# One GPS graph-transformer layer with edge-masked attention and a selected expert

A Trainium2 kernel in raw Bass, and a series of changes to it. Each change is traced through the code, then its result is given.

The kernel handles 384 rows of width 1024 as `NT` = 3 row tiles, with five engine programs in one `nc.Block()` that are ordered by explicit semaphores. The sync engine loads weight blocks into slots, Activation writes a high part of each, Pool or Vector subtracts to form the low part, and the tensor engine multiplies the parts into PSUM banks, returning a slot through `w_used`. Near the end an expert index is read from `pick_i`, that expert's weights are loaded, and `y_sums` adds its contribution onto the sums already held in the six banks of `E_BANKS`, raising `y_done` once per bank. Vector adds five of those banks into `x_rows` and raises `y_ready`, while Activation copies the bank of tile 0, half 0 into `y_copy` and Pool adds that copy into `x_rows`, raising `y_pooled`. The sync engine issues six stores behind these counts, Activation issues a seventh for the last 64 rows of half 1, and the sync engine ends by waiting for `stored` at 112.

## The inputs

The reference program's inputs, by name, type and shape:

~~~text
x: float32 [384, 1024]
src: int32 [12288]
dst: int32 [12288]
edge_type_5: int32 [12288]
L0_gnn_edge_type_weights: float32 [4]
L0_gnn_wq: float32 [1024, 1024]
L0_gnn_bq: float32 [1024]
L0_gnn_wk: float32 [1024, 1024]
L0_gnn_bk: float32 [1024]
L0_gnn_wv: float32 [1024, 1024]
L0_gnn_bv: float32 [1024]
L0_gnn_wiq: float32 [1024, 1024]
L0_gnn_biq: float32 [1024]
L0_gnn_wik: float32 [1024, 1024]
L0_gnn_bik: float32 [1024]
L0_gnn_wiv: float32 [1024, 1024]
L0_gnn_biv: float32 [1024]
L0_gnn_wo: float32 [1024, 1024]
L0_gnn_bo: float32 [1024]
L0_mix_Wq: float32 [1024, 1024]
L0_mix_bq: float32 [1024]
L0_mix_Wk: float32 [1024, 1024]
L0_mix_bk: float32 [1024]
L0_mix_Wv: float32 [1024, 1024]
L0_mix_bv: float32 [1024]
L0_mix_Wo: float32 [1024, 1024]
L0_mix_bo: float32 [1024]
L0_ffn_base_W: float32 [1024, 1024]
L0_ffn_base_b: float32 [1024]
L0_ffn_disc_mu: float32 [8, 1024]
L0_ffn_disc_sigma: float32 [8, 1024]
L0_ffn_down_W: float32 [8, 1024, 64]
L0_ffn_down_b: float32 [8, 64]
L0_ffn_up_W: float32 [8, 64, 1024]
L0_ffn_up_b: float32 [8, 1024]
L0_ffn_conv_W: float32 [8, 1024, 1024]
L0_ffn_conv_b: float32 [8, 1024]
~~~

## The kernel

This version passes the check below. Parts that the changes do not touch are left out, as marked.

~~~python
from contextlib import ExitStack
import concourse.bass as bass
from concourse import mybir
F32 = mybir.dt.float32
F32R = mybir.dt.float32r
I32 = mybir.dt.int32
U32 = mybir.dt.uint32
ALU = mybir.AluOpType
ACT = mybir.ActivationFunctionType
X = mybir.AxisListType.X
ds = bass.ds
P = 128
N = 384
D = 1024
NT = N // P
KB = D // P
HD = 64
HALF = 512
E = 12288
CH = E // P
CJ = 3
STEPS = CH // CJ
STREAMS = 4
SP_ROWS = P // 2
DEEP = CH // STREAMS
QUARTERS = (1, 2, 3, 0)
DEAD = 262144.0
EXPERTS = 8
R = 64
EPS = 1e-5
SCALE = 1.0 / HD ** 0.5
ABSENT = -1e30
FAINTEST = 1e-30
SLOTS = 3
WARM = 21
FILL = 4
FIRST = 32
QUAD = 32
NQ = P // QUAD
JOBS = 40
SPARE = 4
A_SLOTS = (0, 1, 2, SLOTS + SPARE - 1)
A_USES = [(A_SLOTS[a % 4], a // 4) for a in range(FIRST)]
A_BANKS = (0, 1, 6, 7)
DEPTH = len(A_SLOTS) - 1
def adds(j):
    return j - j // GROUP
def slot_use(r):
    return r % SLOTS, FIRST // 4 + r // SLOTS
V2_JOBS = ((0, 1, 2, 3), (5, 6, 7, 8))
K2_FIRST = 4
GROUP = 4
SHARE = HD // GROUP
def pair_jobs(j):
    first = 9 + 4 * j
    if j == KB - 1:
        return None, first + 1, first, first + 2
    return first, first + 1, first + 2, first + 3
TAIL = [slot_use(JOBS + b) for b in range(23)]
SPARE_FIRST = (0, 0, 0, FIRST // 4)
C_USES = TAIL[:16]
E_USES = [(SLOTS + n, SPARE_FIRST[n]) for n in range(SPARE)] + TAIL[16:20]
V_USES = [(SLOTS + n, SPARE_FIRST[n] + 1) for n in range(SPARE)] + TAIL[20:23] + [(SLOTS, 2)]
BIAS_ROW = 96
def score_bank(h, t):
    return 1 if h and t == NT - 1 else 2 + 3 * h + t
V2_BANKS = ((2, 3, 4), (5, 6, 7))
C_ORDER = (((1, 0), (1, 1), (0, 0), (0, 1), (0, 2), (1, 2), (1, 3), (0, 3)),
           ((1, 0), (1, 1), (1, 2), (1, 3), (0, 0), (0, 1), (0, 2), (0, 3)))
C_BANKS = ((3, 4, 6), (0, 5, 2))
E_BANKS = ((3, 2, 6), (0, 4, 5))
V_BANKS = (1, 7)
LN_BANKS = ((6, 4, 2), (6, 4, 0))
C_ID, C_TRI, C_ONES, C_EIDX, C_ONE, C_ALL = 0, 128, 256, 384, 392, 520
def gps_layer(nc, x, out, weights, conv, down, upT, up_b, down_b, conv_b, disc, bias_cols,
              rows, edge_weights, edge_rows, edge_cols, consts):
    with ExitStack() as ctx:
        def sb(name, shape, dt):
            return ctx.enter_context(nc.sbuf_tensor(name, shape, dt))
        def sem(name):
            return ctx.enter_context(nc.semaphore(name))
        key_dram = nc.dram_tensor("key_dram", [CH, P], F32, kind="Internal").ap()
        turn_dram = [nc.dram_tensor(f"turn{h}", [P, NT * N], F32, kind="Internal").ap() for h in range(2)]
        tables = [nc.dram_tensor(f"table{g}", [N * N, 1], F32, kind="Internal").ap() for g in range(STREAMS)]
# ... lines 85 to 94 left out
        U = sb("U", [P, 6 * D], F32)
# ... lines 96 to 128 left out
        def raw_value(j):
            return v2_rows[:, :, j * P:(j + 1) * P] if j else mix_v.rearrange(rows_of_three, t=NT)
# ... lines 131 to 144 left out
        PS = ctx.enter_context(nc.psum_tensor("PS", [P, 8, HALF], F32))
        raw += [V2[:].rearrange("p k n -> p (k n)")[:, n * D:(n + 1) * D] for n in range(3)]
        raw += [mask[:].rearrange("p t n -> p (t n)")[:, 0:D]]
        for part, k_tile, p_tile in ((w_hi, T1[0], probT[0]), (w_lo, T1[1], probT[1])):
            part += [k_tile[:].rearrange("p k n -> p (k n)")[:, n * D:(n + 1) * D] for n in range(3)]
            part += [p_tile[:].rearrange("p t n -> p (t n)")[:, 0:D]]
        row_bo = Q2[:].rearrange("p k n -> p (k n)")[:, 0:2 * D].rearrange("p (r d) -> p r d", r=2)
        k2f = U[:, NT * D:2 * NT * D]
        blank = Q2[:, 0:NT, :]
        nothing = Q2[:, NT:2 * NT, :]
        bias_rows = k2f[BIAS_ROW:BIAS_ROW + 2, 0:D]
        raw_down = k2f[:, D:D + KB * R].rearrange("p (k r) -> p k r", k=KB)
        raw_up = k2f[:, D + 512:D + 512 + KB * R].rearrange("p (k r) -> p k r", k=KB)
        raw_upb = k2f[:, 2 * D:2 * D + KB]
        raw_downb = k2f[:, 2 * D + 8:2 * D + 9]
        h_low = k2f[:, 2 * D + 16:2 * D + 16 + N]
        h_sum = k2f[:, 2 * D + 400:2 * D + 400 + N]
        y_copy = Q2[:].rearrange("p k n -> p (k n)")[:, 2 * D:2 * D + HALF]
        xn_T = V2[:]
        sq_junk = k2f[:, 2 * D + 16:2 * D + 16 + N]
        sq_junk_act = k2f[:, 2 * D + 400:2 * D + 400 + N]
        t0h = T0[0][:].rearrange("p k n -> p (k n)")
        t0l = T0[1][:].rearrange("p k n -> p (k n)")
        wd = t0h[:, 0:KB * P].rearrange("p (k m) -> p k m", k=KB)
        hT = [t0h[:, D:D + N], t0h[:, D + N:D + 2 * N]]
        aug = [t0l[:, c * D:(c + 1) * D].rearrange("p (k m) -> p k m", k=KB) for c in range(2)]
        pc = [T2[c][:].rearrange("p k n -> p (k n)")[:, 0:D] for c in range(2)]
        disc_in = sb("disc_in", [P, 2, EXPERTS, KB], F32)
        dterm = sb("dterm", [P, 5, EXPERTS, KB], F32)
        moments = sb("moments", [P, 4, KB], F32)
        loss = sb("loss", [P, 5, EXPERTS], F32)
        pick_i = sb("pick_i", [P, 1], I32)
        w_in = [sem(f"w_in{s}") for s in range(SLOTS + SPARE)]
# ... lines 178 to 267 left out
        aug_hi = sem("aug_hi")
        aug_ready = sem("aug_ready")
        aug_zero = sem("aug_zero")
        hdown_done = sem("hdown_done")
        hlow_ready = sem("hlow_ready")
        h_step = sem("h_step")
        hT_hi = sem("hT_hi")
        hT_ready = sem("hT_ready")
        pc_hi = sem("pc_hi")
        base_in = sem("base_in")
        pc_zero = sem("pc_zero")
        bias_hi = sem("bias_hi")
        bias_ready = sem("bias_ready")
        pc_ready = sem("pc_ready")
        y_done = sem("y_done")
        y_copied = sem("y_copied")
        y_pooled = sem("y_pooled")
        y_ready = sem("y_ready")
        stored = sem("stored")
        block = ctx.enter_context(nc.Block())
        @block.sync
        def _(sp):
            def load_weights(slot, use, src):
                sp.wait_ge(lo_ready[slot], use + 1)
                sp.dma_start(raw[slot][:], src).then_inc(w_in[slot], 16)
            for t in range(NT):
                sp.dma_start(x_rows[:, t, 0:HALF], x[t * P:(t + 1) * P, 0:HALF]).then_inc(x_in[t][0], 16)
            sp.wait_ge(x_in[1][0], 16)
            load_weights(*A_USES[0], weights[0])
            sp.wait_ge(x_in[2][0], 16)
            load_weights(*A_USES[1], weights[1])
            sp.dma_start(cst[:, C_TRI:C_ALL], consts[:, C_TRI:C_ALL]).then_inc(cst_in, 16)
# ... lines 300 to 318 left out
            def blocks_out(j, h):
                sp.wait_ge(block_ready, j * 6 + 3 * h + 3)
                if j:
                    sp.wait_ge(turned_in[h], 64 * j)
                sp.dma_start(turn_dram[h], blocks).then_inc(block_out, 16)
            def turned_back(j, h):
                sp.wait_ge(block_out, 16 * (2 * j + h + 1))
                if h and j:
                    sp.wait_ge(pT_ready, 2 * j)
                for c in range(NQ):
                    sp.dma_start(landing[h][c * QUAD:(c + 1) * QUAD, :].rearrange("j (a y) -> j a y", a=NQ),
                                 turn_dram[h].rearrange("(a j) (c y) -> c j a y", a=NQ, c=NQ)[c]
                                 ).then_inc(turned_in[h], 16)
# ... lines 332 to 348 left out
                if 7 <= b < 11:
                    load_weights(*E_USES[(b - 7)], weights[72 + 16 + (b - 7)])
            for e in range(4, 8):
                load_weights(*E_USES[e], weights[72 + 16 + e])
            sp.wait_ge(x2_turned, NT)
            sp.dma_start(bias_rows[0:1, :], rows[2:3, :]).then_inc(base_in, 16)
            sp.wait_ge(idx_ready, 1)
            expert = sp.value_load(pick_i[0:1, 0:1], min_val=0, max_val=EXPERTS - 1)
            sp.dma_start(raw_down, down[ds(expert, 1)].rearrange("a p k r -> (a p) k r")).then_inc(small_in, 16)
            sp.dma_start(raw_up, upT[ds(expert, 1)].rearrange("a p k r -> (a p) k r")).then_inc(small_in, 16)
            sp.dma_start(raw_upb, up_b[ds(expert, 1)].rearrange("a p k -> (a p) k")).then_inc(small_in, 16)
            sp.dma_start(raw_downb[0:R, :], down_b[ds(expert, 1)].rearrange("a r o -> (a r) o")).then_inc(small_in, 16)
            sp.dma_start(bias_rows[1:2, :], conv_b[ds(expert, 1)]).then_inc(convb_in, 16)
            for b, (s, use) in enumerate(V_USES):
                load_weights(s, use, conv[ds(expert * 8 + b, 1)].rearrange("a p n -> (a p) n"))
            def store(t, c):
                sp.dma_start(out[t * P:(t + 1) * P, c], x_rows[:, t, c]).then_inc(stored, 16)
            for t in (1, 2):
                sp.wait_ge(y_ready, t)
                store(t, slice(0, HALF))
            sp.wait_ge(y_pooled, 1)
            store(0, slice(0, HALF))
            for t in range(2):
                sp.wait_ge(y_ready, t + 3)
                store(t, slice(HALF, D))
            sp.wait_ge(y_ready, 5)
            sp.dma_start(out[2 * P:2 * P + SP_ROWS, HALF:D], x_rows[0:SP_ROWS, 2, HALF:D]).then_inc(stored, 16)
            sp.wait_ge(stored, 16 * 7)
        @block.gpsimd
        def _(pool):
            def split_lo(slot, use):
                pool.wait_ge(hi_ready[slot], use + 1)
                pool.tensor_tensor(w_lo[slot][:], raw[slot][:], w_hi[slot][:].bitcast(F32),
                                   ALU.subtract).then_inc(lo_ready[slot], 1)
            pool.dma_start(ew[:], edge_weights.partition_broadcast(P)).then_inc(ew_in, 16)
            given = [(lo_ready[s], 1) for s in range(SLOTS + SPARE)] + [
                (w_used[s], 1) for s in range(SLOTS + SPARE)] + [
                (where_ready, 2), (score_read, 1),
                (mixv_ready, 1), (mix_ready, 1), (o_summed, 1)] + [(b, 1) for b in bank_free]
            for n, (s, k) in enumerate(given):
                pool.memset(tiny[:, n:n + 1], 0.0).then_inc(s, k)
            pool.memset(blank, ABSENT).then_inc(blanked, 1)
            pool.memset(nothing, 0.0).then_inc(blanked, 1)
            pool.wait_ge(blanked, 2)
            pool.wait_ge(w_in[A_USES[0][0]], 16)
            for g in QUARTERS:
                pool.dma_start(tables[g].rearrange("(t p n) o -> p t (n o)", t=NT, p=P),
                               nothing if g else blank).then_inc(scattered[g], 16)
            pool.wait_ge(key_calc, 1)
            pool.dma_start(key_dram, erow[:, 0:P]).then_inc(key_out, 16)
            pool.wait_ge(prep, 7)
            pool.wait_ge(scattered[0], 16)
            pool.dma_start(tables[0][::N + 1, :].rearrange("(t p) o -> p (t o)", p=P),
                           ew[:, 3:4].broadcast_to([P, NT]), allow_slow_non_contiguous=True).then_inc(scattered[0], 16)
            for k in range(CH):
                g = QUARTERS[k % STREAMS]
                pool.wait_ge(where_ready, k // CJ + 3)
                pool.wait_ge(scattered[g], 16 * (k // STREAMS + 1 + (g == 0)))
                pool.indirect_dma_start(
                    tables[g], bass.IndirectOffsetOnAxis(ap=where[:, k:k + 1], axis=0),
                    evalue[:, k:k + 1], None, bounds_check=N * N - 1,
                    oob_is_err=False).then_inc(scattered[g], 16)
            for g, into in [(1, later[0]), (2, later[1]), (3, later[2]), (0, mask[:])]:
                pool.wait_ge(scattered[g], 16 * (DEEP + 1 + (g == 0)))
# ... lines 413 to 416 left out
            def mix_lo(j):
                pool.wait_ge(mh_ready, j + 1)
                high, low = (T2[c][:, j, :].rearrange(rows_of_three, t=NT) for c in range(2))
                pool.tensor_tensor(low, raw_value(j), high.bitcast(F32),
                                   ALU.subtract).then_inc(ml_ready, 1)
            def out_lo(j):
                pool.wait_ge(oh_ready, j + 1)
                high, low = (T0[c][:, j, :].rearrange("p (t a i) -> p a t i", t=NT, a=NQ) for c in range(2))
                pool.tensor_tensor(low, attn_o.rearrange("p (a t i) -> p a t i", t=NT, a=NQ), high.bitcast(F32),
                                   ALU.subtract).then_inc(ol_ready, 1)
            def values(j):
                mine = v2_rows[:, :, j * P:(j + 1) * P].rearrange("p t (h d) -> p t h d", h=2)
                pool.wait_ge(v_copied, 2 * NT)
                if j:
                    pool.wait_ge(pv_done, 2 * j)
                pool.tensor_copy(vs[:, :, :, 0:HD], mine).then_inc(vh_ready, 1)
                pool.wait_ge(vh_ready, j + 1)
                pool.tensor_tensor(vs[:, :, :, HD:P], mine, vs[:, :, :, 0:HD].bitcast(F32),
# ... lines 435 to 450 left out
            pool.wait_ge(feat_ready, KB // GROUP)
            pool.dma_start(x_rows, x.rearrange("(t p) d -> p t d", p=P)).then_inc(xr_in, 16)
            for j in range(KB - GROUP, KB):
                mix_lo(j)
# ... lines 455 to 457 left out
            pool.wait_ge(w_used[C_USES[15][0]], C_USES[15][1] + 2)
            pool.memset(t0l[:, 0:2 * D].bitcast(F32), 0.0).then_inc(aug_zero, 1)
            pool.wait_ge(aug_zero, 1)
            pool.memset(hT[0][R:P, :].bitcast(F32), 0.0).then_inc(aug_zero, 1)
            pool.wait_ge(aug_zero, 2)
            pool.memset(hT[1][R:P, :].bitcast(F32), 0.0).then_inc(aug_zero, 1)
            pool.wait_ge(aug_zero, 3)
            pool.memset(hT[0][R:R + 1, :].bitcast(F32), 1.0).then_inc(aug_zero, 1)
            pool.wait_ge(aug_zero, 4)
            pool.memset(hT[0][BIAS_ROW:BIAS_ROW + 2, :].bitcast(F32), 1.0).then_inc(aug_zero, 1)
            pool.wait_ge(aug_zero, 5)
            for part in range(2):
                pool.memset(pc[part][BIAS_ROW:P, :].bitcast(F32), 0.0).then_inc(pc_zero, 1)
                pool.wait_ge(pc_zero, part + 1)
            split_lo(*E_USES[7])
            pool.wait_ge(y_copied, 1)
            pool.tensor_tensor(x_rows[:, 0, 0:HALF], y_copy, x_rows[:, 0, 0:HALF], ALU.add).then_inc(y_pooled, 1)
        @block.scalar
        def _(act):
            def split_hi(slot, use):
                act.wait_ge(w_in[slot], use * 16 + 16)
                act.wait_ge(w_used[slot], use + 1)
                act.activation(w_hi[slot][:], raw[slot][:], ACT.Copy).then_inc(hi_ready[slot], 1)
            def guess_rstd(n):
                t = n % NT
                act.wait_ge(var_ready, t + 3)
                act.activation(rstd[:, 1, t:t + 1], rstd[:, 0, t:t + 1], ACT.Sqrt).then_inc(rstd_guess, 1)
            def norm_rows(which, done):
                guess_rstd(NT * which)
                guess_rstd(NT * which + 1)
                act.wait_ge(rstd_ready, 2)
                act.activation(xn_rows[:, 1, :], x_rows[:, 1, :], ACT.Identity, scale=rstd[:, 2, 1:2],
                               bias=rstd[:, 3, 1:2]).then_inc(done, 1)
                guess_rstd(NT * which + 2)
            def turned(t, which=0):
                b = LN_BANKS[which][t]
                return PS[:, b:b + 2, :].rearrange("p b (k n) -> p (b k) n", k=4), slice(t * P, (t + 1) * P)
            for t in range(NT):
                act.dma_start(x_rows[:, t, HALF:D], x[t * P:(t + 1) * P, HALF:D]).then_inc(x_in[t][1], 16)
            act.dma_start(cst[:, 0:C_TRI], consts[:, 0:C_TRI]).then_inc(id_in, 16)
            act.wait_ge(warm_ready, 1)
# ... lines 499 to 506 left out
            for t in range(NT):
                act.wait_ge(xt_turned, t + 1)
                banks, r = turned(t)
                ks = slice(0, 4 if t == 2 else KB)
                act.activation(xT[0][:, ks, r], banks[:, ks, :], ACT.Copy).then_inc(xt_hi, 1)
                if t == 0:
                    split_hi(*A_USES[0])
# ... lines 514 to 521 left out
            for a in range(FIRST):
# ... lines 523 to 530 left out
                act.activation(Q2[:, j, :] if m == 3 else [T0, T1, T2][m][0][:, j, :],
                               PS[:, A_BANKS[a % 4], 0:N], ACT.Identity,
                               bias=bias[:, a:a + 1]).then_inc(bank_free[a % 4] if m == 3 else evac_hi, 1)
                if a == KB:
                    act.wait_ge(cst_in, 16)
                    act.activation(head_ones[:], cst[:, C_ONES:C_ONES + P], ACT.Copy).then_inc(aprep, 1)
            def v2_out(half):
                slot, use = slot_use(V2_JOBS[half][3])
                for t in range(NT):
# ... lines 540 to 543 left out
                    act.activation(v2_rows[:, t, half * HALF:(half + 1) * HALF], PS[:, V2_BANKS[half][t], :],
                                   ACT.Copy).then_inc(v_copied, 1)
            def k2_hi(j, r):
                slot, use = slot_use(r)
                act.wait_ge(w_used[slot], use + 2)
                act.activation(k_part[0], PS[:, 0, 0:N], ACT.Identity,
                               bias=bias[:, 4 * KB + j:4 * KB + j + 1]).then_inc(kh_ready, 1)
            def q2_hi(j):
                if j:
                    act.wait_ge(score_done, 6 * j)
                act.activation(q_part[0][:], Q2[:, j, :], ACT.Copy).then_inc(qh_ready, 1)
            for r in range(9):
                if r < 8:
# ... lines 557 to 566 left out
            def turned_hi(j, h):
                act.wait_ge(turned_in[h], 64 * (j + 1))
                act.wait_ge(pv_done, 2 * j + h)
                act.activation(probT[0][:].rearrange("p m (a x) -> p a m x", a=NQ),
                               landing[h].rearrange("p (a m x) -> p a m x", a=NQ, m=NT),
                               ACT.Copy).then_inc(pT_hi, 1)
            def pair(j):
                rk, rq, rm, rv = pair_jobs(j)
                last = j == KB - 1
                ahead = [slot_use(9 + 4 * j + n) for n in range(1, 5)]
                def exps(h):
                    act.wait_ge(nmax_ready, j * 2 + (h + 1))
                    for t in range(NT):
                        act.activation(prob[:, h, t, :], prob[:, h, t, :], ACT.Exp, bias=nmax[:, h, t:t + 1],
                                       scale=SCALE, accum_out=ssum[:, h, t:t + 1]).then_inc(exp_done, 1)
                def normalise(h):
                    act.wait_ge(recip_done, j * 2 + (h + 1))
                    for t in range(NT):
                        act.activation(prob[:, h, t, :], prob[:, h, t, :], ACT.Copy,
                                       scale=rsum[:, h, t:t + 1]).then_inc(prob_ready, 1)
                def square(dst, bank, n, r):
                    slot, use = slot_use(r)
                    act.wait_ge(w_used[slot], use + 2)
                    act.activation(dst, PS[:, bank, 0:N], ACT.Square,
                                   bias=bias[:, n * KB + j:n * KB + j + 1]).then_inc(sq_done, 1)
# ... lines 592 to 626 left out
                if j % GROUP == GROUP - 1:
                    act.wait_ge(feat_added, adds(j))
                    act.activation(feat[0].rearrange(rows_of_three, t=NT), feat_sum, ACT.Copy).then_inc(feat_hi, 1)
                turned_hi(j, 0)
                mix_value(j, rv)
                if j:
                    out_hi(j - 1)
            def mix_value(j, rv):
                slot, use = slot_use(rv)
                act.wait_ge(w_used[slot], use + 2)
                act.wait_ge(vs_ready, j + 1)
                act.activation(raw_value(j), PS[:, 1, 0:N].rearrange(rows_of_three, t=NT), ACT.Identity,
                               bias=bias[:, 8 * KB + j:8 * KB + j + 1]).then_inc(mixv_ready, 1)
            def pv_copy(j, h):
                act.wait_ge(pv_done, j * 2 + (h + 1))
                if j and h == 0:
                    act.wait_ge(ol_ready, j)
                rows_in_psum = slice(64 * (1 - h), 64 * (1 - h) + 64)
                act.activation(attn_o[64 * h:64 * h + 64, :], PS[rows_in_psum, 7, 0:N],
                               ACT.Copy).then_inc(pv_copied, 1)
            def mix_hi(j):
                act.wait_ge(mix_ready, j + 2)
                act.activation(T2[0][:, j, :].rearrange(rows_of_three, t=NT), raw_value(j),
                               ACT.Copy).then_inc(mh_ready, 1)
            def out_hi(j):
                act.wait_ge(o_summed, j * 2 + 3)
                act.activation(T0[0][:, j, :].rearrange("p (t a i) -> p a t i", t=NT, a=NQ),
                               attn_o.rearrange("p (a t i) -> p a t i", t=NT, a=NQ), ACT.Copy).then_inc(oh_ready, 1)
            for j in range(KB):
                pair(j)
# ... lines 657 to 665 left out
            def x2_high(t):
                act.wait_ge(x2_turned, t + 1)
                banks, r = turned(t, 1)
                act.activation(xT[0][:, :, r], banks, ACT.Copy).then_inc(x2_hi, 1)
            def x2_copy(t):
                act.wait_ge(x2_done, t + 1)
                banks, r = turned(t, 1)
                act.activation(xn_T[:, :, r], banks, ACT.Copy).then_inc(x2_copied, 1)
            act.wait_ge(pv_done, 2 * KB)
            for b in range(5, 16):
# ... lines 676 to 700 left out
            split_hi(*E_USES[7])
            for b in range(5):
                split_hi(*V_USES[b])
            act.wait_ge(hdown_done, 1)
            act.activation(h_low[0:R, :], PS[R:2 * R, 7, 0:N], ACT.Copy).then_inc(hlow_ready, 1)
            split_hi(*V_USES[5])
            act.wait_ge(h_step, 2)
            act.activation(hT[0][0:R, :], h_sum[0:R, :], ACT.Copy).then_inc(hT_hi, 1)
            split_hi(*V_USES[6])
            split_hi(*V_USES[7])
            for half in range(2):
                slot, use = V_USES[4 * half + 3]
                act.wait_ge(w_used[slot], use + 2)
                act.activation(pc[0][0:BIAS_ROW, half * HALF:(half + 1) * HALF], PS[0:BIAS_ROW, V_BANKS[half], :],
                               ACT.Copy).then_inc(pc_hi, 1)
            act.wait_ge(y_done, 1)
            act.activation(y_copy, PS[:, E_BANKS[0][0], :], ACT.Copy).then_inc(y_copied, 1)
            act.wait_ge(y_ready, 5)
            act.dma_start(out[2 * P + SP_ROWS:3 * P, HALF:D], x_rows[SP_ROWS:P, NT - 1, HALF:D]).then_inc(stored, 16)
        @block.vector
        def _(dve):
            normed = [0]
            def step(ins):
                normed[0] += 1
                ins.then_inc(norm_step, 1)
                dve.wait_ge(norm_step, normed[0])
            def half_stats(t, c):
                dve.bn_stats(stats[:, t, c, :], x_rows[:, t, c * HALF:(c + 1) * HALF]).then_inc(norm_step, 1)
                normed[0] += 1
            def row_stats(t):
                dve.wait_ge(norm_step, normed[0])
                step(dve.bn_aggr(mv[:, t, :], stats[:, t, :, :].rearrange("p c s -> p (c s)")))
                dve.tensor_scalar(rstd[:, 0, t:t + 1], mv[:, t, 1:2], EPS, None, ALU.add).then_inc(var_ready, 1)
            def row_norm(which, t, done):
                v, y, z, m = (rstd[:, c, t:t + 1] for c in range(4))
                dve.wait_ge(rstd_guess, t + 3)
# ... lines 737 to 743 left out
                if which or t != 1:
                    dve.tensor_scalar(xn_rows[:, t, :], x_rows[:, t, :], mv[:, t, 0:1], z,
                                      ALU.subtract, ALU.mult).then_inc(done, 1)
            def turned(t, which=0):
                b = LN_BANKS[which][t]
                return PS[:, b:b + 2, :].rearrange("p b (k n) -> p (b k) n", k=4), slice(t * P, (t + 1) * P)
            dve.memset(w_lo[2][:, 0:P + HALF].bitcast(F32), 0.0).then_inc(warm_ready, 1)
            def first_stats(t):
                for c in range(2):
                    dve.wait_ge(x_in[t][c], 16)
                    half_stats(t, c)
            def first_var(ts):
                dve.wait_ge(norm_step, normed[0])
                for t in ts:
                    dve.bn_aggr(mv[:, t, :], stats[:, t, :, :].rearrange("p c s -> p (c s)")).then_inc(norm_step, 1)
                normed[0] += len(ts)
                dve.wait_ge(norm_step, normed[0])
                c = slice(ts[0], ts[-1] + 1)
                dve.tensor_scalar(rstd[:, 0, c], mv[:, c, 1], EPS, None, ALU.add).then_inc(var_ready, 1)
            def first_roots(ts, guess):
                c = slice(ts[0], ts[-1] + 1)
                v, y, z = (rstd[:, n, c] for n in range(3))
                dve.wait_ge(rstd_guess, guess)
                step(dve.reciprocal(y, y))
                step(dve.tensor_tensor(z, y, v, ALU.mult))
                step(dve.scalar_tensor_tensor(out=z, in0=z, scalar=-0.5, in1=y, op0=ALU.mult, op1=ALU.mult))
                step(dve.scalar_tensor_tensor(out=z, in0=z, scalar=1.5, in1=y, op0=ALU.add, op1=ALU.mult))
# ... lines 771 to 782 left out
            def split_weights(slot, use):
                dve.wait_ge(hi_ready[slot], use + 1)
                dve.tensor_tensor(w_lo[slot][:], raw[slot][:], w_hi[slot][:].bitcast(F32),
                                  ALU.subtract).then_inc(lo_ready[slot], 1)
# ... lines 787 to 807 left out
            dve.scalar_tensor_tensor(out=erow[:, 0:P], in0=erow[:, 0:P], scalar=float(N), in1=erow[:, P:2 * P],
                                     op0=ALU.mult, op1=ALU.add).then_inc(key_calc, 1)
            split_weights(*A_USES[1])
            dve.wait_ge(aprep, 2)
            dve.tensor_tensor(ew[:], ew_t[:, 0:4], ew_t[:, 4:8], ALU.add).then_inc(prep, 1)
            dve.wait_ge(prep, 6)
            dve.tensor_scalar(ew[:], ew[:], 1.0 / SCALE, FAINTEST, ALU.mult, ALU.max).then_inc(prep, 1)
            src_c, dst_c, type_c = (ecol[:, c * CH:(c + 1) * CH] for c in range(3))
            dve.scalar_tensor_tensor(out=ekey[:], in0=src_c, scalar=float(N), in1=dst_c,
                                     op0=ALU.mult, op1=ALU.add).then_inc(prep, 1)
            dve.wait_ge(prep, 8)
            dve.wait_ge(cst_in, 16)
# ... lines 820 to 824 left out
            for w in range(1, 5):
                dve.wait_ge(prep, 12 + w)
                dve.tensor_tensor(typed[0], typed[0], typed[w], ALU.add).then_inc(prep, 1)
            dve.wait_ge(prep, 17)
            for a in range(2, DEPTH + 1):
                split_weights(*A_USES[a])
            def job(a):
# ... lines 832 to 842 left out
                dve.scalar_tensor_tensor(out=where[:, these], in0=dup[:, these], scalar=DEAD,
                                         in1=ekey[:, these], op0=ALU.mult,
                                         op1=ALU.add).then_inc(where_ready, 1)
                if 0 < a < FIRST + 2 - DEPTH:
                    split_weights(*(A_USES[a + DEPTH] if a + DEPTH < FIRST else slot_use(a + DEPTH - FIRST)))
# ... lines 848 to 854 left out
            def flat(table):
                return table.rearrange("p t n -> p (t n)")
            def fold_table(g):
                dve.wait_ge(table_in[0], 16)
                dve.wait_ge(table_in[g], 16)
                if g > 1:
                    dve.wait_ge(mask_step, g - 1)
                dve.copy_predicated(flat(later[0]), flat(later[g]).bitcast(U32), flat(later[g])).then_inc(mask_step, 1)
            def merge_tables():
                dve.wait_ge(first_mask_in, 16)
                dve.wait_ge(mask_step, STREAMS - 2)
                dve.copy_predicated(flat(mask[:]), flat(later[0]).bitcast(U32), flat(later[0])).then_inc(mask_step, 1)
                dve.wait_ge(mask_step, STREAMS - 1)
# ... lines 868 to 880 left out
            def k2_lo(j):
                dve.wait_ge(kh_ready, j + 1)
                dve.scalar_tensor_tensor(out=k_part[1], in0=PS[:, 0, 0:N],
                                         scalar=bias[:, 4 * KB + j:4 * KB + j + 1], in1=k_part[0].bitcast(F32),
                                         op0=ALU.add, op1=ALU.subtract).then_inc(kl_ready, 1)
            def q2_lo(j):
                dve.wait_ge(qh_ready, j + 1)
                dve.tensor_tensor(q_part[1][:], Q2[:, j, :], q_part[0][:].bitcast(F32),
                                  ALU.subtract).then_inc(ql_ready, 1)
# ... lines 890 to 900 left out
            def pv_sum(j, h):
                r = slice(64 * h, 64 * h + 64)
                dve.wait_ge(pv_copied, j * 2 + (h + 1))
                dve.scalar_tensor_tensor(out=attn_o[r, :], in0=PS[r, 7, 0:N],
                                         scalar=bias[r, 5 * KB + j:5 * KB + j + 1], in1=attn_o[r, :],
                                         op0=ALU.add, op1=ALU.add).then_inc(o_summed, 1)
            def turned_lo(j, h):
                dve.wait_ge(pT_hi, 2 * j + h + 1)
                dve.tensor_tensor(probT[1][:].rearrange("p m (a x) -> p a m x", a=NQ),
                                  landing[h].rearrange("p (a m x) -> p a m x", a=NQ, m=NT),
                                  probT[0][:].rearrange("p m (a x) -> p a m x", a=NQ).bitcast(F32),
                                  ALU.subtract).then_inc(pT_ready, 1)
            def pair(j):
# ... lines 914 to 928 left out
                def reciprocals(h):
                    dve.wait_ge(exp_done, j * 6 + (3 * h + 3))
                    dve.reciprocal(rsum[:, h, :], ssum[:, h, :]).then_inc(recip_done, 1)
                def turn_blocks(h):
                    dve.wait_ge(block_out, 16 * (2 * j + h))
                    for t in range(NT):
                        dve.wait_ge(prob_ready, j * 6 + 3 * h + t + 1)
                        dve.transpose(blocks.rearrange("p (c m t i) -> p t m c i", c=NQ, m=NT, t=NT)[:, t],
                                      prob[:, h, t, :].rearrange("p (m c i) -> p m c i", m=NT, c=NQ)
                                      ).then_inc(block_ready, 1)
# ... lines 939 to 960 left out
                if j % GROUP:
# ... lines 962 to 964 left out
                    dve.tensor_tensor(feat_sum, feat_sum, sq_q.rearrange(rows_of_three, t=NT),
                                      ALU.add).then_inc(feat_added, 1)
                split_weights(*ahead[3])
                if j % GROUP == GROUP - 1:
# ... lines 969 to 986 left out
            def add_rows(r):
                if r:
                    dve.wait_ge(res_ready, r * NT)
                for t in range(NT):
                    dve.tensor_tensor(x_rows[:, t, :], x_rows[:, t, :], row_bo[:, r, :], ALU.add).then_inc(res_ready, 1)
            def add_sums(half, t):
                c = slice(half * HALF, (half + 1) * HALF)
# ... lines 994 to 998 left out
                dve.tensor_tensor(x_rows[:, t, c], PS[:, C_BANKS[half][t], :], x_rows[:, t, c],
                                  ALU.add).then_inc(x2_ready, 1)
            def x2_low(t):
                dve.wait_ge(x2_hi, t + 1)
                banks, r = turned(t, 1)
                dve.tensor_tensor(xT[1][:, :, r], banks, xT[0][:, :, r].bitcast(F32),
                                  ALU.subtract).then_inc(x2_done, 1)
# ... lines 1006 to 1034 left out
            dve.wait_ge(x2_copied, NT)
            dve.tensor_reduce(moments[:, 0, :], xn_T, X, ALU.add).then_inc(moment_done, 1)
            for k in range(3):
                if k:
# ... lines 1039 to 1042 left out
            def lstep(ins):
                ls[0] += 1
                ins.then_inc(loss_step, 1)
                dve.wait_ge(loss_step, ls[0])
# ... lines 1047 to 1076 left out
            def split_p(half):
                c = slice(half * HALF, (half + 1) * HALF)
                dve.wait_ge(pc_hi, half + 1)
                dve.tensor_tensor(pc[1][0:BIAS_ROW, c], PS[0:BIAS_ROW, V_BANKS[half], :],
                                  pc[0][0:BIAS_ROW, c].bitcast(F32), ALU.subtract).then_inc(pc_ready, 1)
            split_weights(*V_USES[0])
            dve.wait_ge(convb_in, 16)
            dve.wait_ge(base_in, 16)
            dve.wait_ge(pc_zero, 2)
            dve.tensor_copy(pc[0][BIAS_ROW:BIAS_ROW + 2, :], bias_rows).then_inc(bias_hi, 1)
            dve.wait_ge(bias_hi, 1)
            dve.tensor_tensor(pc[1][BIAS_ROW:BIAS_ROW + 2, :], bias_rows,
                              pc[0][BIAS_ROW:BIAS_ROW + 2, :].bitcast(F32), ALU.subtract).then_inc(bias_ready, 1)
            for b in (1, 2, 3):
                split_weights(*V_USES[b])
            dve.wait_ge(hlow_ready, 1)
            dve.tensor_tensor(h_sum[0:R, :], PS[0:R, 7, 0:N], h_low[0:R, :], ALU.add).then_inc(h_step, 1)
            dve.wait_ge(h_step, 1)
            dve.tensor_scalar(h_sum[0:R, :], h_sum[0:R, :], raw_downb[0:R, :], 0.0, ALU.add, ALU.max).then_inc(h_step, 1)
            split_weights(*V_USES[4])
            split_weights(*V_USES[5])
            dve.wait_ge(hT_hi, 1)
            dve.tensor_tensor(hT[1][0:R, :], h_sum[0:R, :], hT[0][0:R, :].bitcast(F32), ALU.subtract).then_inc(hT_ready, 1)
            split_weights(*V_USES[6])
            split_weights(*V_USES[7])
            split_p(0)
            split_p(1)
            def final_rows(half, t):
                c = slice(half * HALF, (half + 1) * HALF)
                dve.wait_ge(y_done, half * NT + t + 1)
                dve.tensor_tensor(x_rows[:, t, c], PS[:, E_BANKS[half][t], :], x_rows[:, t, c],
                                  ALU.add).then_inc(y_ready, 1)
            for t in (1, 2):
                final_rows(0, t)
            for t in range(NT):
                final_rows(1, t)
        @block.tensor
        def _(pe):
            def turn(t, turned, which=0, halves=False):
                for k in range(KB):
                    last = pe.transpose(PS[:, LN_BANKS[which][t] + k // 4, (k % 4) * P:(k % 4 + 1) * P],
                                        xn_rows[:, t, k * P:(k + 1) * P], ident)
                    if halves and k == 3:
                        last.then_inc(turned, 1)
                last.then_inc(turned, 1)
            def column_job(slot, use, src, bank):
                o = PS[:, bank, 0:N]
                pe.wait_ge(hi_ready[slot], use + 1)
                for part in range(2):
                    for k in range(KB):
                        pe.matmul(o, w_hi[slot][:, k * P:(k + 1) * P], src[part][:, k, :],
# ... lines 1128 to 1133 left out
            def rows_of(bank, src, weights_in, part, slot, kp, k2, t, start, stop):
                return pe.matmul(bank, src[part][:, 2 * kp + k2, t * P:(t + 1) * P],
                                 weights_in[slot][:, k2 * HALF:(k2 + 1) * HALF], start=start, stop=stop)
            def row_block(slot, use, src, banks, kp, first, final=False):
                pe.wait_ge(hi_ready[slot], use + 1)
                for part in range(2):
# ... lines 1140 to 1147 left out
                last.then_inc(w_used[slot], 1)
            def row_tile(bank, src, t, kp, uses, first, final):
                lasts = []
                for n, (slot, use) in enumerate(uses):
# ... lines 1152 to 1176 left out
            def first_part(r, ks):
                for k in ks:
                    pe.matmul(PS[:, A_BANKS[0], r], w_hi[A_SLOTS[0]][:, k * P:(k + 1) * P],
                              xT[0][:, k, r], start=(r.start == 0 and k == 0), stop=False)
            def whole_part(a, wide, part, start, stop):
                for k in range(KB):
                    last = pe.matmul(PS[:, A_BANKS[a], 0:N], wide[A_SLOTS[a]][:, k * P:(k + 1) * P],
                                     xT[part][:, k, :], start=(start and k == 0), stop=(stop and k == KB - 1))
                return last
# ... lines 1186 to 1198 left out
            pe.wait_ge(lo_ready[A_SLOTS[0]], 2)
            whole_part(0, w_lo, 0, False, True).then_inc(w_used[A_SLOTS[0]], 1)
            whole_part(1, w_hi, 1, False, False)
            pe.wait_ge(lo_ready[A_SLOTS[1]], 2)
            whole_part(1, w_lo, 0, False, True).then_inc(w_used[A_SLOTS[1]], 1)
            for a in range(2, FIRST):
                pe.wait_ge(bank_free[a % 4], a // 4 + 1)
# ... lines 1206 to 1245 left out
            def coefficients(j):
                pe.wait_ge(feat_hi, j // GROUP + 1)
                pe.matmul(PS[:, 0, 0:N], head_ones[:], feat[0], start=True, stop=False)
                pe.wait_ge(feat_ready, j // GROUP + 1)
                pe.matmul(PS[:, 0, 0:N], head_ones[:], feat[1], start=False, stop=True).then_inc(coeff_done, 1)
            pe.wait_ge(aprep, 3)
            for j in range(KB):
# ... lines 1253 to 1281 left out
            for half in range(2):
                banks = [PS[:, b, :] for b in C_BANKS[half]]
                uses = C_USES[8 * half:8 * half + 8]
                for b in range(half == 0, 5 if half else 8):
                    mixer, kp = C_ORDER[half][b]
                    pe.wait_ge(ml_ready if mixer else ol_ready, 2 * kp + 2)
                    row_block(*uses[b], T2 if mixer else T0, banks, kp, b == 0, b == 7)
                    if half == 0 and b in (1, 2):
# ... lines 1290 to 1305 left out
                    pe.wait_ge(x2_copied, 1)
                lasts = row_tile(PS[:, E_BANKS[0][t], :], xT, t, 0, E_USES[0:4], True, False)
                if t == 0:
                    pe.wait_ge(x2n_ready, 3)
                    turn(2, x2_turned, 1)
            for (slot, use), last in zip(E_USES[0:4], lasts):
                last.then_inc(w_used[slot], 1)
            pe.wait_ge(x2_copied, NT)
            for b in range(4):
                row_block(*E_USES[4 + b], xT, [PS[:, n, :] for n in E_BANKS[1]], b, b == 0)
                if b == 0:
                    pe.wait_ge(cst_in, 16)
                    pe.wait_ge(loss_step, 7)
                    pe.matmul(PS[:, 7, 0:EXPERTS], ones_f32, loss[:, 0, :], start=True, stop=True).then_inc(loss_sum, 1)
            def y_sums(half):
                c = slice(half * HALF, (half + 1) * HALF)
                pe.wait_ge(pc_ready, half + 1)
                for t in range(NT):
                    r = slice(t * P, (t + 1) * P)
                    o = PS[:, E_BANKS[half][t], :]
                    pe.matmul(o, hT[0][:, r], pc[0][:, c], start=False, stop=False)
                    pe.matmul(o, hT[1][:, r], pc[0][:, c], start=False, stop=False)
                    pe.matmul(o, hT[0][:, r], pc[1][:, c], start=False, stop=True).then_inc(y_done, 1)
            def x_down():
                pe.wait_ge(down_ready, 1)
                for k in range(KB):
                    for part in range(2):
                        last = pe.matmul(PS[:, 7, 0:N], wd[:, k, :], xT[part][:, k, :],
                                         start=(k == 0 and part == 0), stop=(k == KB - 1 and part == 1))
                last.then_inc(hdown_done, 1)
            x_down()
            pe.wait_ge(aug_ready, 2)
            for b, (s, use) in enumerate(V_USES):
                half, kp = b // 4, b % 4
                o = PS[:, V_BANKS[half], :]
                if b == 4:
                    pe.wait_ge(h_step, 1)
                pe.wait_ge(hi_ready[s], use + 1)
# ... lines 1344 to 1356 left out
def columns(w):
    return w.reshape(KB, P, KB, P).transpose(2, 1, 0, 3).reshape(KB, P, D)
def halves(w):
    return w.reshape(4, 2, P, 2, HALF).transpose(3, 0, 2, 1, 4).reshape(8, P, D)
def kernel(**inputs):
# ... lines 1362 to 1409 left out
    args = {k: nc.dram_tensor(k, v.shape, mybir.dt.from_np(v.dtype), kind="ExternalInput").ap()
            for k, v in arrays.items()}
    out = nc.dram_tensor("out", (N, D), F32, kind="ExternalOutput").ap()
# ... lines 1413 to 1416 left out
~~~

## The check

Each version is built for the chip and then run in the instruction-level simulator with its race detector on. The run must end, and the outputs must be finite and agree with the reference within bounds. A version can fail by a data race (a PSUM bank conflict among them), a semaphore race, a deadlock, NaN or inf, wrong values, a read of memory that it has not written, or a refusal by the build. The simulator fills memory that was never written with NaN and refuses most reads of bytes that still belong to an earlier tile.

## Change 1, to the kernel above

~~~diff
--- before.py
+++ after.py
@@ -280,8 +280,6 @@
         bias_ready = sem("bias_ready")
         pc_ready = sem("pc_ready")
         y_done = sem("y_done")
-        y_copied = sem("y_copied")
-        y_pooled = sem("y_pooled")
         y_ready = sem("y_ready")
         stored = sem("stored")
         block = ctx.enter_context(nc.Block())
@@ -361,19 +359,13 @@
             sp.dma_start(bias_rows[1:2, :], conv_b[ds(expert, 1)]).then_inc(convb_in, 16)
             for b, (s, use) in enumerate(V_USES):
                 load_weights(s, use, conv[ds(expert * 8 + b, 1)].rearrange("a p n -> (a p) n"))
-            def store(t, c):
-                sp.dma_start(out[t * P:(t + 1) * P, c], x_rows[:, t, c]).then_inc(stored, 16)
-            for t in (1, 2):
-                sp.wait_ge(y_ready, t)
-                store(t, slice(0, HALF))
-            sp.wait_ge(y_pooled, 1)
-            store(0, slice(0, HALF))
-            for t in range(2):
-                sp.wait_ge(y_ready, t + 3)
-                store(t, slice(HALF, D))
-            sp.wait_ge(y_ready, 5)
-            sp.dma_start(out[2 * P:2 * P + SP_ROWS, HALF:D], x_rows[0:SP_ROWS, 2, HALF:D]).then_inc(stored, 16)
-            sp.wait_ge(stored, 16 * 7)
+            for half in range(2):
+                c = slice(half * HALF, (half + 1) * HALF)
+                for t in range(NT):
+                    sp.wait_ge(y_ready, half * NT + t + 1)
+                    mine = P if half * NT + t < 2 * NT - 1 else SP_ROWS
+                    sp.dma_start(out[t * P:t * P + mine, c], x_rows[0:mine, t, c]).then_inc(stored, 16)
+            sp.wait_ge(stored, 16 * (2 * NT + 1))
         @block.gpsimd
         def _(pool):
             def split_lo(slot, use):
@@ -470,8 +462,6 @@
                 pool.memset(pc[part][BIAS_ROW:P, :].bitcast(F32), 0.0).then_inc(pc_zero, 1)
                 pool.wait_ge(pc_zero, part + 1)
             split_lo(*E_USES[7])
-            pool.wait_ge(y_copied, 1)
-            pool.tensor_tensor(x_rows[:, 0, 0:HALF], y_copy, x_rows[:, 0, 0:HALF], ALU.add).then_inc(y_pooled, 1)
         @block.scalar
         def _(act):
             def split_hi(slot, use):
@@ -713,9 +703,7 @@
                 act.wait_ge(w_used[slot], use + 2)
                 act.activation(pc[0][0:BIAS_ROW, half * HALF:(half + 1) * HALF], PS[0:BIAS_ROW, V_BANKS[half], :],
                                ACT.Copy).then_inc(pc_hi, 1)
-            act.wait_ge(y_done, 1)
-            act.activation(y_copy, PS[:, E_BANKS[0][0], :], ACT.Copy).then_inc(y_copied, 1)
-            act.wait_ge(y_ready, 5)
+            act.wait_ge(y_ready, 2 * NT)
             act.dma_start(out[2 * P + SP_ROWS:3 * P, HALF:D], x_rows[SP_ROWS:P, NT - 1, HALF:D]).then_inc(stored, 16)
         @block.vector
         def _(dve):
@@ -1101,15 +1089,14 @@
             split_weights(*V_USES[7])
             split_p(0)
             split_p(1)
-            def final_rows(half, t):
+            def final_rows(half):
                 c = slice(half * HALF, (half + 1) * HALF)
-                dve.wait_ge(y_done, half * NT + t + 1)
-                dve.tensor_tensor(x_rows[:, t, c], PS[:, E_BANKS[half][t], :], x_rows[:, t, c],
-                                  ALU.add).then_inc(y_ready, 1)
-            for t in (1, 2):
-                final_rows(0, t)
-            for t in range(NT):
-                final_rows(1, t)
+                for t in range(NT):
+                    dve.wait_ge(y_done, half * NT + t + 1)
+                    dve.tensor_tensor(x_rows[:, t, c], PS[:, E_BANKS[half][t], :], x_rows[:, t, c],
+                                      ALU.add).then_inc(y_ready, 1)
+            final_rows(0)
+            final_rows(1)
         @block.tensor
         def _(pe):
             def turn(t, turned, which=0, halves=False):
~~~

The change removes the Activation copy into `y_copy` and the Pool add that finished `x_rows[:, 0, 0:HALF]`, has `final_rows` on the Vector engine do all six adds in order, and rewrites the store loop. Two things are to be checked: whether each `y_ready` count waited for covers the add into the `x_rows` slice then stored, and whether the DMAs raise `stored` to `16 * (2 * NT + 1)`.

`final_rows(0)` and `final_rows(1)` issue six Vector adds, t = 0, 1, 2 in each half, and each carries `.then_inc(y_ready, 1)`. The Trainium skill's page on PSUM states that the Vector queue is strict FIFO, so a count of n stands for adds 1 to n. The store loop waits for `half * NT + t + 1` and then reads `x_rows[0:mine, t, c]`, rows of the slice that this very add writes. Activation waits for `2 * NT`, which is 6, before it stores rows 64 to 127 of the last slice.

Each add waits for the `y_done` count raised by the third `y_sums` matmul into its own bank. The banks are 3, 2, 6, 0, 4 and 5, all different, and the Activation copy that read bank 3 beside the adds is gone.

The loop issues six DMAs, with `mine` at 128 for five and 64 for the sixth, and Activation issues one. Seven times 16 is 112, and `16 * (2 * NT + 1)` is 112. The waits on `y_copied` and `y_pooled` leave together with the lines that raised them, so no engine waits for a missing producer.

Verdict: it passes the check.

Result: the version passed the check.

## Change 2, on top of change 1

~~~diff
--- before.py
+++ after.py
@@ -280,6 +280,8 @@
         bias_ready = sem("bias_ready")
         pc_ready = sem("pc_ready")
         y_done = sem("y_done")
+        y_copied = sem("y_copied")
+        y_pooled = sem("y_pooled")
         y_ready = sem("y_ready")
         stored = sem("stored")
         block = ctx.enter_context(nc.Block())
@@ -703,7 +705,9 @@
                 act.wait_ge(w_used[slot], use + 2)
                 act.activation(pc[0][0:BIAS_ROW, half * HALF:(half + 1) * HALF], PS[0:BIAS_ROW, V_BANKS[half], :],
                                ACT.Copy).then_inc(pc_hi, 1)
-            act.wait_ge(y_ready, 2 * NT)
+            act.wait_ge(y_done, 1)
+            act.activation(y_copy, PS[:, E_BANKS[0][0], :], ACT.Copy).then_inc(y_copied, 1)
+            act.wait_ge(y_ready, 5)
             act.dma_start(out[2 * P + SP_ROWS:3 * P, HALF:D], x_rows[SP_ROWS:P, NT - 1, HALF:D]).then_inc(stored, 16)
         @block.vector
         def _(dve):
~~~

The change declares `y_copied` and `y_pooled` again, restores the Activation copy from `PS` into `y_copy`, and sets the wait before the last Activation store to `y_ready` 5. Two things are to be checked: whether the copy's accesses to bank `E_BANKS[0][0]` and `y_copy` conflict with no other engine's, and whether `y_ready` at 5 implies that the add into `x_rows[SP_ROWS:P, NT - 1, HALF:D]` has finished.

The restored copy follows `act.wait_ge(y_done, 1)` and reads `PS[:, E_BANKS[0][0], :]`, which is bank 3 on 128 partitions. In the version it starts from, `final_rows(0)` at t = 0 also waits for `y_done` 1 and reads bank 3. `y_sums(0)` waits for `pc_ready` 1, so `y_done` 1 puts the copy behind the Vector engine's `split_p(0)`; `split_p(1)` and the add come after that. The add waits for nothing from `y_copied`, and the copy waits for nothing from `y_ready`.

One increment therefore releases two readers of one bank. The Trainium skill's page on PSUM counts a Scalar read against a Vector read in the same bank and quadrant as a collision that returns wrong data, and the add's result goes to `out`. `y_copy` starts at column `2 * D` of `Q2`, past `row_bo`, and does not decide.

`y_ready` 5 covers the adds through half 1, t = 1. `x_rows[SP_ROWS:P, NT - 1, HALF:D]` is written by the sixth add, so this store races too. It stands behind the copy on Activation's queue, so bank 3 is met first.

Verdict: it fails with a data race.

Result: the version failed with a data race.

~~~text
PsumBankConflict: PSUM bank conflict (core 0): Activation READ(PS) and the earlier DVE READ(PS) both use PSUM bank 3, partitions 0-31, and nothing orders them: the earlier instruction is DVE instruction #686 and engine Activation is only synchronized with DVE instructions through #684. Two engines may not access one 2048-byte PSUM bank within the same 32-partition quadrant at the same time, reads included and whether or not their bytes overlap (here partitions 0-127 on DVE and 0-127 on Activation): the bank is one single-ported RAM per partition and the hardware does not arbitrate. On trn2 the NEFF runs to completion and NRT reports TRAINIUM_NC_ERROR_TYPE_PSUM_COLLISION (NRT_EXEC_COMPLETED_WITH_ERR, code 1004), a colliding read can return corrupted data and a colliding Activation or DVE write is mostly dropped; measured for every pairing of a PE write, an Activation read or write and a DVE read or write in one block, clean across quadrants and across banks. Order the two with a semaphore wait, or put them on different banks. (neuron-cc's scheduler fences such pairs, in a pass concourse does not run; Tile serializes the accesses to each PSUM bank.)
[cut]
~~~

## Change 3, to the kernel above

~~~diff
--- before.py
+++ after.py
@@ -21,7 +21,7 @@
 CJ = 3
 STEPS = CH // CJ
 STREAMS = 4
-SP_ROWS = P // 2
+PIECE = HALF // 2
 DEEP = CH // STREAMS
 QUARTERS = (1, 2, 3, 0)
 DEAD = 262144.0
@@ -372,7 +372,7 @@
                 sp.wait_ge(y_ready, t + 3)
                 store(t, slice(HALF, D))
             sp.wait_ge(y_ready, 5)
-            sp.dma_start(out[2 * P:2 * P + SP_ROWS, HALF:D], x_rows[0:SP_ROWS, 2, HALF:D]).then_inc(stored, 16)
+            store(2, slice(HALF, HALF + PIECE))
             sp.wait_ge(stored, 16 * 7)
         @block.gpsimd
         def _(pool):
@@ -715,8 +715,8 @@
                                ACT.Copy).then_inc(pc_hi, 1)
             act.wait_ge(y_done, 1)
             act.activation(y_copy, PS[:, E_BANKS[0][0], :], ACT.Copy).then_inc(y_copied, 1)
-            act.wait_ge(y_ready, 5)
-            act.dma_start(out[2 * P + SP_ROWS:3 * P, HALF:D], x_rows[SP_ROWS:P, NT - 1, HALF:D]).then_inc(stored, 16)
+            act.wait_ge(y_ready, 6)
+            act.dma_start(out[2 * P:3 * P, HALF + PIECE:D], x_rows[:, 2, HALF + PIECE:D]).then_inc(stored, 16)
         @block.vector
         def _(dve):
             normed = [0]
@@ -1101,15 +1101,18 @@
             split_weights(*V_USES[7])
             split_p(0)
             split_p(1)
-            def final_rows(half, t):
-                c = slice(half * HALF, (half + 1) * HALF)
-                dve.wait_ge(y_done, half * NT + t + 1)
-                dve.tensor_tensor(x_rows[:, t, c], PS[:, E_BANKS[half][t], :], x_rows[:, t, c],
+            def final_rows(done, half, t, own):
+                c = slice(half * HALF + own.start, half * HALF + own.stop)
+                dve.wait_ge(y_done, done)
+                dve.tensor_tensor(x_rows[:, t, c], PS[:, E_BANKS[half][t], own], x_rows[:, t, c],
                                   ALU.add).then_inc(y_ready, 1)
-            for t in (1, 2):
-                final_rows(0, t)
-            for t in range(NT):
-                final_rows(1, t)
+            whole = slice(0, HALF)
+            final_rows(2, 0, 1, whole)
+            final_rows(3, 0, 2, whole)
+            final_rows(4, 1, 0, whole)
+            final_rows(5, 1, 1, whole)
+            final_rows(6, 1, 2, slice(0, PIECE))
+            final_rows(7, 1, 2, slice(PIECE, HALF))
         @block.tensor
         def _(pe):
             def turn(t, turned, which=0, halves=False):
@@ -1318,14 +1321,17 @@
                     pe.wait_ge(loss_step, 7)
                     pe.matmul(PS[:, 7, 0:EXPERTS], ones_f32, loss[:, 0, :], start=True, stop=True).then_inc(loss_sum, 1)
             def y_sums(half):
-                c = slice(half * HALF, (half + 1) * HALF)
                 pe.wait_ge(pc_ready, half + 1)
                 for t in range(NT):
                     r = slice(t * P, (t + 1) * P)
-                    o = PS[:, E_BANKS[half][t], :]
-                    pe.matmul(o, hT[0][:, r], pc[0][:, c], start=False, stop=False)
-                    pe.matmul(o, hT[1][:, r], pc[0][:, c], start=False, stop=False)
-                    pe.matmul(o, hT[0][:, r], pc[1][:, c], start=False, stop=True).then_inc(y_done, 1)
+                    wide = PIECE if half and t == NT - 1 else HALF
+                    for first in range(0, HALF, wide):
+                        c = slice(half * HALF + first, half * HALF + first + wide)
+                        o = PS[:, E_BANKS[half][t], first:first + wide]
+                        pe.matmul(o, hT[0][:, r], pc[0][:, c], start=False, stop=False)
+                        pe.matmul(o, hT[1][:, r], pc[0][:, c], start=False, stop=False)
+                        pe.matmul(o, hT[0][:, r], pc[1][:, c], start=False,
+                                  stop=(first + wide == HALF)).then_inc(y_done, 1)
             def x_down():
                 pe.wait_ge(down_ready, 1)
                 for k in range(KB):
~~~

The change splits the last output tile by columns at `PIECE` instead of by rows at `SP_ROWS`, in the matmuls, adds and stores. Two things are to be checked: whether `final_rows` may read the first piece of bank `E_BANKS[1][2]` at `y_done` 6 given the matmuls `y_sums` issues next, and whether `y_ready` 5 and 6 each cover the `x_rows` columns stored after them.

For half 1 and t = 2, `wide` is `PIECE`, 256, so `y_sums` runs its inner loop twice on bank `E_BANKS[1][2]`, which is bank 5. Three matmuls write columns 0 to 255, and the third raises `y_done` to 6. Three more write columns 256 to 511 and the last raises it to 7. The tensor engine waits for nothing between the two groups.

`final_rows(6, 1, 2, slice(0, PIECE))` starts at `y_done` 6 and reads columns 0 to 255 of bank 5 on 128 partitions. Of these six matmuls that count covers the first three only, so the second three can be writing bank 5 during the read. The columns are disjoint, but the Trainium skill's page on PSUM states that a tensor-engine write and a Vector read in one bank and quadrant collide even at disjoint columns. This is the race.

The stores are counted correctly. The fifth add writes `x_rows` columns 512 to 767 and the sixth 768 to 1023, matching the waits for 5 and 6, and seven DMAs bring `stored` to 112.

Verdict: it fails with a data race.

Result: the version failed with a data race.

~~~text
PsumBankConflict: PSUM bank conflict (core 0): DVE READ(PS) and the earlier PE WRITE(PS) both use PSUM bank 5, partitions 0-31, and nothing orders them: the earlier instruction is PE instruction #2523 and engine DVE is only synchronized with PE instructions through #2520. Two engines may not access one 2048-byte PSUM bank within the same 32-partition quadrant at the same time, reads included and whether or not their bytes overlap (here partitions 0-127 on PE and 0-127 on DVE): the bank is one single-ported RAM per partition and the hardware does not arbitrate. On trn2 the NEFF runs to completion and NRT reports TRAINIUM_NC_ERROR_TYPE_PSUM_COLLISION (NRT_EXEC_COMPLETED_WITH_ERR, code 1004), a colliding read can return corrupted data and a colliding Activation or DVE write is mostly dropped; measured for every pairing of a PE write, an Activation read or write and a DVE read or write in one block, clean across quadrants and across banks. Order the two with a semaphore wait, or put them on different banks. (neuron-cc's scheduler fences such pairs, in a pass concourse does not run; Tile serializes the accesses to each PSUM bank.)
[cut]
~~~

## Change 4, to the kernel above

~~~diff
--- before.py
+++ after.py
@@ -470,8 +470,6 @@
                 pool.memset(pc[part][BIAS_ROW:P, :].bitcast(F32), 0.0).then_inc(pc_zero, 1)
                 pool.wait_ge(pc_zero, part + 1)
             split_lo(*E_USES[7])
-            pool.wait_ge(y_copied, 1)
-            pool.tensor_tensor(x_rows[:, 0, 0:HALF], y_copy, x_rows[:, 0, 0:HALF], ALU.add).then_inc(y_pooled, 1)
         @block.scalar
         def _(act):
             def split_hi(slot, use):
~~~

The change removes the last two Pool instructions, the wait on `y_copied` and the add of `y_copy` into `x_rows[:, 0, 0:HALF]`. Two things are to be checked: whether `x_rows[:, 0, 0:HALF]` holds its final sum when `store(0, slice(0, HALF))` reads it, and whether some instruction still raises `y_pooled` to the 1 that the sync engine waits for.

For half 0, the Vector engine's loop is `for t in (1, 2)`, so its adds leave `x_rows[:, 0, 0:HALF]` alone. That slice received its final sum from the Pool add that is deleted here. Activation still copies the bank into `y_copy` and raises `y_copied`, but the sum stays out of `x_rows`, so `store(0, slice(0, HALF))` would send an unfinished value.

That store stands behind `sp.wait_ge(y_pooled, 1)`. In the kernel before the diff, a count of 1 ordered the store after the Pool add, so no other increment could come before that add, and the add is the only printed line that raises `y_pooled`. With the add gone, Pool's program ends at `split_lo(*E_USES[7])` and `y_pooled` stays at 0.

The sync engine issues the two stores for t = 1 and 2, worth 32 on `stored`, and then stops at that wait. Vector reaches `y_ready` 5 without it, and Activation's store adds 16, making 48. The other four stores, worth 64, are queued behind the wait, so 112 is never reached. The sync program cannot end, and the wrong slice is never stored.

Verdict: it deadlocks.

Result: the version deadlocked.

~~~text
DeadlockException: Deadlock detected!
simulate(): machine quiescent with 5 timeline(s) still parked — deadlock:
  Core 0: SP is stuck at I-613 (DMACopy, kernel.py:365): y_pooled (Sem246) is 0 and must be >= 1. Nothing found on this core adds to it.
  Core 0: PL is stuck at I-6299 (EventSemaphore, just after kernel.py:381): barrier_Pool_Activation_PE_DVE_SP_gather (Sem96) is 3 and must be >= 4. SP I-6296 (Drain, just after kernel.py:375) would add 1, but comes 5 instructions after I-613, where SP is stuck.
  Core 0: ACT is stuck at I-6291 (EventSemaphore, just after kernel.py:717): barrier_Pool_Activation_PE_DVE_SP_release (Sem97) is 0 and must be >= 1. PL I-6300 (EventSemaphore) would add 4, but comes 1 instruction after I-6299, where PL is stuck.
[cut]
~~~
